# Reordering the sync engine's per-slot DMA work (gate store, gate spread, z store) and retiming the tile load in the software pipeline

A Trainium2 kernel in raw Bass, reviewed for correctness before it was run.

## The reference

~~~python
import numpy as np
import jax
import jax.numpy as jnp
def _softmax(x, axis=-1):
    return jax.nn.softmax(x, axis=axis)
def _gelu(x):
    return jax.nn.gelu(x, approximate=True)
def _silu(x):
    return jax.nn.silu(x)
def _sigmoid(x):
    return jax.nn.sigmoid(x)
def _layernorm(x, axis=-1, eps=1e-05):
    m = jnp.mean(x, axis=axis, keepdims=True)
    v = jnp.var(x, axis=axis, keepdims=True)
    return (x - m) / jnp.sqrt(v + eps)
def _scatter_add(tgt, idx, src, axis=0):
    return tgt.at[idx].add(src)
def _segment_sum(src, seg, n):
    return jax.ops.segment_sum(src, seg, n)
kernel_name = 'mk_metaformer_d1_conv_nchw128_r2_715e45'
def setup_inputs(seed: int=0):
    np.random.seed(seed)
    _w = jnp.asarray
    def _rec_inputs():
        import jax
        import jax.numpy as jnp
        _gk = jax.random.key(seed)
        x = -9.26e-05 + 0.9999 * jax.random.normal(jax.random.fold_in(_gk, 1), (8, 64, 96, 96), jnp.float32)
        return x
    x = _rec_inputs()
    def _L0_conv_setup():
        import jax, jax.numpy as jnp
        import numpy as np
        SP = 4
        HEADS = 8
        SHIFTS = (0, 2)
        def _rel_pos_index(sp):
            coords = np.stack(np.meshgrid(np.arange(sp), np.arange(sp), indexing='ij'))
            coords = coords.reshape(2, -1)
            rel = coords[:, :, None] - coords[:, None, :]
            rel = rel.transpose(1, 2, 0).astype(np.int64)
            rel[..., 0] += sp - 1
            rel[..., 1] += sp - 1
            rel[..., 0] *= 2 * sp - 1
            return rel.sum(-1)
        def _window_attend(xh, qkv_w, lepe_w, bias, sp, heads, scale):
            B, c, H, W = xh.shape
            hd = c // heads
            h, w = (H // sp, W // sp)
            qkv = jnp.einsum('oi,bihw->bohw', qkv_w, xh)
            q, k, v = jnp.split(qkv, 3, axis=1)
            lepe = jax.lax.conv_general_dilated(v, lepe_w, (1, 1), 'SAME', feature_group_count=c)
            def part(t):
                t = t.reshape(B, hd, heads, h, sp, w, sp)
                t = t.transpose(0, 3, 5, 2, 4, 6, 1)
                return t.reshape(B * h * w, heads, sp * sp, hd)
            q, k, v, lepe = map(part, (q, k, v, lepe))
            attn = jnp.einsum('nhqc,nhkc->nhqk', q * scale, k) + bias[None]
            attn = jax.nn.softmax(attn, axis=-1)
            out = jnp.einsum('nhqk,nhkc->nhqc', attn, v) + lepe
            out = out.reshape(B, h, w, heads, sp, sp, hd)
            out = out.transpose(0, 6, 3, 1, 4, 2, 5).reshape(B, c, H, W)
            return out
        key = jax.random.key(seed)
        k1, k2, k3, k4 = jax.random.split(key, 4)
        x = jax.random.normal(k1, (8, 64, 96, 96), dtype=jnp.float32)
        qkv_w = jax.random.normal(k2, (96, 32), dtype=jnp.float32) * 0.05
        lepe_w = jax.random.normal(k3, (32, 1, 3, 3), dtype=jnp.float32) * 0.05
        bias_table = jax.random.normal(k4, (49, 8), dtype=jnp.float32) * 0.02
        return {'x': x, 'qkv_w': qkv_w, 'lepe_w': lepe_w, 'bias_table': bias_table}
    _L0_conv_all = _L0_conv_setup()
    _L0_conv_in = {k: v for k, v in _L0_conv_all.items() if k in ('qkv_w', 'lepe_w', 'bias_table')}
    del _L0_conv_all
    def _L0_ffn_setup():
        import jax, jax.numpy as jnp
        import numpy as np
        B, N, D, C, E, K = (8, 4096, 64, 64, 8, 2)
        key = jax.random.key(seed)
        k0, k1, k2 = jax.random.split(key, 3)
        x = jax.random.normal(k0, (B, N, D), dtype=jnp.float32)
        router_w = jax.random.normal(k1, (D, E), dtype=jnp.float32) * 0.05
        router_b = jnp.zeros((E,), dtype=jnp.float32)
        expert_w = jax.random.normal(k2, (E, D, C), dtype=jnp.float32) * (1.0 / np.sqrt(D))
        expert_b = jnp.zeros((E, C), dtype=jnp.float32)
        return {'x': x, 'router_w': router_w, 'router_b': router_b, 'expert_w': expert_w, 'expert_b': expert_b}
    _L0_ffn_all = _L0_ffn_setup()
    _L0_ffn_in = {k: v for k, v in _L0_ffn_all.items() if k in ('router_w', 'router_b', 'expert_w', 'expert_b')}
    del _L0_ffn_all
    return {'x': x, 'L0_conv_qkv_w': _L0_conv_in['qkv_w'], 'L0_conv_lepe_w': _L0_conv_in['lepe_w'], 'L0_conv_bias_table': _L0_conv_in['bias_table'], 'L0_ffn_router_w': _L0_ffn_in['router_w'], 'L0_ffn_router_b': _L0_ffn_in['router_b'], 'L0_ffn_expert_w': _L0_ffn_in['expert_w'], 'L0_ffn_expert_b': _L0_ffn_in['expert_b']}
def reference(x, L0_conv_qkv_w, L0_conv_lepe_w, L0_conv_bias_table, L0_ffn_router_w, L0_ffn_router_b, L0_ffn_expert_w, L0_ffn_expert_b):
    import jax
    import jax.numpy as jnp
    def _L0_conv_ref(x, qkv_w, lepe_w, bias_table):
        import jax, jax.numpy as jnp
        import numpy as np
        SP = 4
        HEADS = 8
        SHIFTS = (0, 2)
        def _rel_pos_index(sp):
            coords = np.stack(np.meshgrid(np.arange(sp), np.arange(sp), indexing='ij'))
            coords = coords.reshape(2, -1)
            rel = coords[:, :, None] - coords[:, None, :]
            rel = rel.transpose(1, 2, 0).astype(np.int64)
            rel[..., 0] += sp - 1
            rel[..., 1] += sp - 1
            rel[..., 0] *= 2 * sp - 1
            return rel.sum(-1)
        def _window_attend(xh, qkv_w, lepe_w, bias, sp, heads, scale):
            B, c, H, W = xh.shape
            hd = c // heads
            h, w = (H // sp, W // sp)
            qkv = jnp.einsum('oi,bihw->bohw', qkv_w, xh)
            q, k, v = jnp.split(qkv, 3, axis=1)
            lepe = jax.lax.conv_general_dilated(v, lepe_w, (1, 1), 'SAME', feature_group_count=c)
            def part(t):
                t = t.reshape(B, hd, heads, h, sp, w, sp)
                t = t.transpose(0, 3, 5, 2, 4, 6, 1)
                return t.reshape(B * h * w, heads, sp * sp, hd)
            q, k, v, lepe = map(part, (q, k, v, lepe))
            attn = jnp.einsum('nhqc,nhkc->nhqk', q * scale, k) + bias[None]
            attn = jax.nn.softmax(attn, axis=-1)
            out = jnp.einsum('nhqk,nhkc->nhqc', attn, v) + lepe
            out = out.reshape(B, h, w, heads, sp, sp, hd)
            out = out.transpose(0, 6, 3, 1, 4, 2, 5).reshape(B, c, H, W)
            return out
        B, C, H, W = x.shape
        c = C // 2
        hd = c // HEADS
        scale = hd ** (-0.5)
        idx = _rel_pos_index(SP)
        bias = bias_table[idx.reshape(-1)].reshape(SP * SP, SP * SP, HEADS)
        bias = bias.transpose(2, 0, 1)
        results = []
        for s in SHIFTS:
            xs = jnp.roll(x, (-s, -s), axis=(1, 2)) if s > 0 else x
            halves = (xs[:, :c], xs[:, c:])
            outs = [_window_attend(xh, qkv_w, lepe_w, bias, SP, HEADS, scale) for xh in halves]
            if s > 0:
                outs = [jnp.roll(o, (s, s), axis=(1, 2)) for o in outs]
            results.append(jnp.concatenate(outs, axis=1))
        return results[0] + results[1]
    def _L0_ffn_ref(x, router_w, router_b, expert_w, expert_b):
        import jax, jax.numpy as jnp
        import numpy as np
        B, N, D, C, E, K = (8, 4096, 64, 64, 8, 2)
        router_probs = jax.nn.softmax(x @ router_w + router_b, axis=-1)
        top_p, top_i = jax.lax.top_k(router_probs, K)
        top_p = top_p / jnp.sum(top_p, axis=-1, keepdims=True)
        expert_out = jnp.einsum('bnd,edc->bnec', x, expert_w) + expert_b
        gathered = jnp.take_along_axis(expert_out, top_i[..., None], axis=2)
        return jnp.einsum('bnk,bnkc->bnc', top_p, gathered)
    def _gn(v, G=32, eps=1e-05):
        B_, C_, H_, W_ = v.shape
        g = v.reshape(B_, G, C_ // G, H_, W_)
        m = jnp.mean(g, axis=(2, 3, 4), keepdims=True)
        s = jnp.var(g, axis=(2, 3, 4), keepdims=True)
        return ((g - m) / jnp.sqrt(s + eps)).reshape(v.shape)
    def _ln_c(v, eps=1e-06):
        m = jnp.mean(v, axis=1, keepdims=True)
        s = jnp.var(v, axis=1, keepdims=True)
        return (v - m) / jnp.sqrt(s + eps)
    def _ln_t(v, eps=1e-05):
        m = jnp.mean(v, axis=-1, keepdims=True)
        s = jnp.var(v, axis=-1, keepdims=True)
        return (v - m) / jnp.sqrt(s + eps)
    def _to_tokens(v):
        B_, C_, H_, W_ = v.shape
        return v.reshape(B_, C_, H_ * W_).transpose(0, 2, 1)
    def _from_tokens(t, like):
        B_, C_, H_, W_ = like.shape
        return t.transpose(0, 2, 1).reshape(B_, C_, H_, W_)
    x = x + _L0_conv_ref(_ln_c(x), L0_conv_qkv_w, L0_conv_lepe_w, L0_conv_bias_table)
    t = _to_tokens(x)
    t = t + _L0_ffn_ref(_ln_t(t), L0_ffn_router_w, L0_ffn_router_b, L0_ffn_expert_w, L0_ffn_expert_b)
    x = _from_tokens(t, x)
    return x
_drawn_inputs = setup_inputs
def setup_inputs(seed=0):
    import zlib
    import numpy as np
    out = dict(_drawn_inputs(seed))
    spreads = {'L0_ffn_router_b': (0.0, 0.1), 'L0_ffn_expert_b': (0.0, 0.1)}
    factors = {'L0_conv_bias_table': 2.965}
    for name, (base, spread) in spreads.items():
        noise = np.random.default_rng([zlib.crc32(name.encode()), seed]).standard_normal(out[name].shape)
        drawn = base * np.exp(spread * noise) if base else spread * noise
        out[name] = jnp.asarray(drawn.astype(out[name].dtype))
    for name, factor in factors.items():
        out[name] = (out[name] * factor).astype(out[name].dtype)
    return out
~~~

## The kernel before

This version passed the check below.

Parts that the change does not touch are left out, as marked.

~~~python
from contextlib import ExitStack
import numpy as np
import concourse.bass as bass
from concourse import mybir
FP32 = mybir.dt.float32
BF16 = mybir.dt.bfloat16
ALU = mybir.AluOpType
ACT = mybir.ActivationFunctionType
AX = mybir.AxisListType
B, C, H, W = 8, 64, 96, 96
CH = C // 2
HEADS, HD = 8, 4
SP = 4
TOK = SP * SP
E = 8
ROLL = 2
STRIPS = H // SP
SPX = SP * W
WIN = W // SP
UW = 8
UNITS = WIN // UW
UPX = UW * TOK
KEYS = 4 * TOK
UK = UW * KEYS
PADW = W + 2
TSLOT = 2 * UNITS
TBLK = SPX // 128
GE = 2 * E
N_UNIT, N_STRIP, N_TILE = B * STRIPS * UNITS, B * STRIPS, B * STRIPS // 2
IMT = STRIPS // 2
LN1_EPS, LN2_EPS = 1e-6, 1e-5
POOL_TAPS = 3
LAG = dict(
    centre=0, variance=1, store_xn=2, load_strips=9, value=11, query_key=12,
    spread_k=13, turn_v=14, place_bias=15, spread_v=17, score=16, shift=17,
    turn_p=19, product=20, divide=23,
    tap_products=15, pool_taps=16, taps=19, add_taps=24,
    store_z=24, load_tile=33, y_first=37, y_second=38, tile_sum=39, tile_variance=40, router=41, logits=42,
    take_logits=43, gates=45, gap_exp=46, turn_gates=47, pair_yn=47, store_gates=48, spread_gates=49,
    expert_bias=52, products=53, experts=54, tile_out=56)
PERIOD = STRIPS * UNITS
DEPTH = LAG["tile_out"]
HEAD = -(-DEPTH // PERIOD) * PERIOD
PAIRS = E // 2
PRODUCT_AT = {(0, 1): 0, (1, 0): 1, (1, 1): 2, (2, 0): 3}
EXPERT_AT = {(0, 0): 0, (1, 0): 1, (1, 1): 2, (2, 0): 3}
class Slot:
    def __init__(self, number, turn=None):
        self.n, self.turn = number, turn
    def _item(self, lag, span, total):
        at = self.n - LAG[lag]
        if self.turn is None and not 0 <= at // span < total:
            return None
        k = at // span
        return (k if self.turn is None else self.turn * (PERIOD // span) + k), k
    def unit(self, lag):
        return self._item(lag, 1, N_UNIT)
    def strip(self, lag):
        return self._item(lag, UNITS, N_STRIP) if (self.n - LAG[lag]) % UNITS == 0 else None
    def in_strip(self, lag):
        got = self._item(lag, UNITS, N_STRIP)
        return got and (*got, (self.n - LAG[lag]) % UNITS)
    def tile(self, lag):
        return self._item(lag, TSLOT, N_TILE) if (self.n - LAG[lag]) % TSLOT == 0 else None
    def in_tile(self, lag):
        got = self._item(lag, TSLOT, N_TILE)
        return got and (*got, (self.n - LAG[lag]) % TSLOT)
    def image(self, r, per_image):
        return r // per_image if self.turn is None else self.turn + r // per_image
    def later(self, residue, least):
        assert self.turn is None or residue >= least
        return residue >= least
def strips_to(s, count):
    return min(count, N_STRIP) if s.turn is None else count
def tiles_to(s, count):
    return min(count, N_TILE) if s.turn is None else count
def units_to(s, count):
    return min(count, N_UNIT) if s.turn is None else count
def pipeline(eng, body):
    turns = (N_UNIT - HEAD) // PERIOD - 1
    for n in range(HEAD):
        body(Slot(n))
    with eng.Fori(0, turns) as turn:
        for n in range(HEAD, HEAD + PERIOD):
            body(Slot(n, turn))
    for n in range(HEAD + turns * PERIOD, N_UNIT + DEPTH + 1):
        body(Slot(n))
def _constants():
    p = np.arange(128)
    g = p // CH
    o32 = np.arange(CH)[None, :]
    same64 = (p[:, None] // C == p[None, :] // C).astype(np.float32)
    parts = {
        "ident": np.eye(128),
        "centre": np.eye(128) - same64 / C,
        "mean": same64 / C,
        "mask_q": ((p[:, None] // 16 & 1) == np.arange(2)[None, :]) * HD ** -0.5,
        "ones": (g[:, None] == o32 // 16 * 2 + o32 // 2 % 2) & (p[:, None] // TOK % 2 == o32 % 2),
        "rank": np.tile(E - np.arange(E), (128, 1)),
        "eps1": np.full((128, 1), LN1_EPS),
        "eps2": np.full((128, 1), LN2_EPS),
    }
    return {name: a.astype(np.float32) for name, a in parts.items()}
def _place(parts):
    at, cols = {}, 0
    for name, a in parts.items():
        at[name] = (cols, a.shape[1])
        cols += a.shape[1]
    return at, cols
CONSTS = _constants()
TABLE_AT, TABLE_COLS = _place({**CONSTS, "wq": CONSTS["ident"], "wk": CONSTS["ident"], "wv": CONSTS["ident"],
                               "wo": CONSTS["ident"], "taps": np.zeros((128, 9)), "bias": np.zeros((128, KEYS)),
                               "router": np.zeros((128, GE)), "router_bias": np.zeros((128, 1)),
                               "experts": np.zeros((128, E // 2 * C)), "expert_bias": np.zeros((128, 128))})
def tile_channels():
    return [half * CH + h * HEADS + c * 2 + y for c in range(4) for h in range(HD) for half in range(2) for y in range(2)]
def lay_tables(qkv_w, lepe_w, bias_table, router_w, router_b, expert_w, expert_b):
    t = np.zeros((128, TABLE_COLS), np.float32)
    def put(name, rows, col, value):
        at, n = TABLE_AT[name]
        t[:, at:at + n][rows, col] = value
    for name, a in CONSTS.items():
        put(name, slice(0, 128), slice(0, a.shape[1]), a)
    for g in range(4):
        roll, half = g // 2, g % 2
        rows = slice(g * CH, (g + 1) * CH)
        for h in range(HD):
            for m in range(HEADS):
                a, b, y = m // 4, m // 2 % 2, m % 2
                for part, name in ((0, "wq"), (1, "wk")):
                    put(name, rows, g * CH + a * 16 + h * 4 + m % 4, qkv_w[part * CH + h * HEADS + m])
                here = (h - 1) % HD if roll and a and b else h
                one = qkv_w[2 * CH + here * HEADS + m]
                put("wv", rows, g * CH + h * 8 + y * 4 + b * 2 + a, one)
# ... lines 135 to 145 left out
    for half in range(2):
        rows = slice(half * C, (half + 1) * C)
        put("router", rows, slice(half * E, (half + 1) * E), router_w[order])
        for p in range(E // 2):
            put("experts", rows, slice(p * C, (p + 1) * C), expert_w[2 * p + half][np.ix_(order, order)])
# ... lines 151 to 153 left out
def metaformer_block(nc, x, x_tile, tables, out):
    ctx = ExitStack()
    with ctx:
        def sb(name, shape, dt=FP32):
            return ctx.enter_context(nc.sbuf_tensor(name, shape, dt))
        def sem(name):
            return ctx.enter_context(nc.semaphore(name))
        def sems(name):
            return [sem(name + "0"), sem(name + "1")]
        z = nc.dram_tensor("z", [B, 128, H * W], FP32, kind="Internal").ap()
        xn = nc.dram_tensor("xn", [B, C, H, W], FP32, kind="Internal").ap()
        gate_rows = nc.dram_tensor("gate_rows", [2, GE, SPX], FP32, kind="Internal").ap()
# ... lines 166 to 198 left out
        logitT = sb("logitT", [GE, SPX])
        logits = sb("logits", [128, TBLK * GE])
        gate_tmp = sb("gate_tmp", [128, 5, TBLK * GE])
        gate_vec = sb("gate_vec", [128, 6, TBLK * 2])
        gateT = sb("gateT", [GE, 2, SPX])
        gate_wide = sb("gate_wide", [128, PAIRS, 2, SPX])
        yn_pair = sb("yn_pair", [128, 2, 2, SPX])
        gx = sb("gx", [128, 2, 2, SPX])
        y_out = sb("y_out", [128, 2, SPX])
        banks = [ctx.enter_context(nc.psum_tensor(f"bank{n}", [128, 512], FP32)) for n in range(8)]
# ... lines 209 to 216 left out
        k_spread, v_spread, spread_cleared = sems("k_spread"), sems("v_spread"), sem("spread_cleared")
        banks_written, bias_made, bias_placed = sem("banks_written"), sem("bias_made"), sem("bias_placed")
        score_made, max_made, shifted = sem("score_made"), sem("max_made"), sem("shifted")
        exp_made, probT_made, pv_made = sem("exp_made"), sem("probT_made"), sem("pv_made")
        log_made, inv_made, picked = sem("log_made"), sem("inv_made"), sem("picked")
        tap_made, pool_lepe_made, lepe_step, fin_made = (
            sem("tap_made"), sem("pool_lepe_made"), sem("lepe_step"), sem("fin_made"))
        z_stored, tile_loaded, out_stored = sems("z_stored"), sems("tile_loaded"), sems("out_stored")
        y_step, y_made = sem("y_step"), sem("y_made")
        fc_made, fc_saved, fsq_made, fvar_made = sem("fc_made"), sem("fc_saved"), sem("fsq_made"), sem("fvar_made")
        fln_made, frstd_made, yn_made = sem("fln_made"), sem("frstd_made"), sem("yn_made")
        logitT_made, logitT_saved, logit_made = sem("logitT_made"), sem("logitT_saved"), sem("logit_made")
        logit_saved, gap_made, gap_exp, gate_step = (
            sem("logit_saved"), sem("gap_made"), sem("gap_exp"), sem("gate_step"))
        yn_paired = sems("yn_paired")
        gates_made, gateT_made, gateT_saved = sem("gates_made"), sem("gateT_made"), sem("gateT_saved")
        gate_stored, gate_spread = sems("gate_stored"), [sem(f"gate_spread{p}") for p in range(PAIRS)]
        gx_made, expert_made, y_out_made = sem("gx_made"), sem("expert_made"), sem("y_out_made")
        passed = sem("passed")
        def wait_alone(eng, signal, count):
            eng.wait_ge(signal, count)
            eng.sem_inc(passed, 1)
        def windows(rows):
            return rows.rearrange("p (r n w) -> p n r w", r=SP, w=SP)
        def by_window(flat):
            return flat.rearrange("p (n r w) -> p n r w", r=SP, w=SP)
        def vrows(r, dr, dw):
            at = (r % STRIPS) * (SP * PADW) + (dr + 1) * PADW
            return vpad[:, at:at + SP * PADW].rearrange("p (r w) -> p r w", w=PADW)[:, :, dw + 1:dw + 1 + W]
        def per_row(flat):
            return flat.rearrange("p (r j) -> p r j", j=TOK)
        def over_keys(vec):
            return vec.unsqueeze(2).broadcast_to([128, UW * 4, TOK])
        LOGITS_AT = SPX
        MM = nc.tensor.matmul
        N_SPREAD_CLEARED = 2
        XS_DMAS, TILE_DMAS, K_DMAS, V_DMAS, GATE_DMAS = 5, 10, 8, 16, 2
        block = ctx.enter_context(nc.Block())
        @block.sync
        def _(sp):
            sp.dma_start(table[:, :], tables).then_inc(table_loaded, 16)
            x_flat, xt_flat = x.rearrange("b c r w -> b c (r w)"), x_tile.rearrange("b c r w -> b c (r w)")
            xn_flat = xn.rearrange("b c r w -> b c (r w)")
            out_flat = out.rearrange("b c r w -> b c (r w)")
            def load_x(r, im):
                for half in range(2):
                    at = (r % IMT * (2 * SP) + half * SP) * W
                    sp.dma_start(xa[half * C:(half + 1) * C, r % 2, :],
                                 x_flat[bass.ds(im, 1)][:, :, at:at + SPX].rearrange("b c n -> c (b n)"))\
                        .then_inc(x_loaded[r % 2], 16)
            load_x(0, 0)
            def slot(s):
                ahead = s.n + 5
                if ahead % TSLOT == 0 and (s.turn is not None or ahead // TSLOT < N_TILE):
                    r = ahead // TSLOT
                    k = r if s.turn is None else s.turn * IMT + r
                    if r % IMT == 2:
                        wait_alone(sp, xn_stored[r % 2], k // 2 * 32)
                    load_x(r, s.image(r, IMT))
                if ti := s.tile("store_xn"):
                    k, r = ti
                    wait_alone(sp, xn_made, k + 1)
                    im = bass.ds(s.image(r, IMT), 1)
                    for half in range(2):
                        at = (r % IMT * (2 * SP) + half * SP) * W
                        sp.dma_start(xn_flat[im][:, :, at:at + SPX].rearrange("b c n -> c (b n)"),
                                     xa[half * C:(half + 1) * C, r % 2, :]).then_inc(xn_stored[r % 2], 16)
                if ti := s.tile("load_strips"):
                    k, r = ti
                    if r % IMT == 0:
                        wait_alone(sp, xn_stored[r % 2], (k // 2 + 1) * 32)
                    if r % IMT < IMT - 1:
                        wait_alone(sp, xn_stored[(r + 1) % 2], ((k + 1) // 2 + 1) * 32)
                    if s.later(r, 2):
                        wait_alone(sp, k_made, (k - 1) * 2)
                    im, ring, t = bass.ds(s.image(r, IMT), 1), r % 2, r % IMT
                    def put(rows, at, src_c, row, n):
                        sp.dma_start(xs[rows, 2 * ring:2 * ring + 2, :].rearrange("p a n -> p (a n)")[:, at * W:(at + n) * W],
                                     xn_flat[im][:, src_c, row * W:(row + n) * W]
                                     .rearrange("b c n -> c (b n)")).then_inc(xs_loaded[ring], 16)
                    put(slice(0, C), 0, slice(0, C), t * (2 * SP), 2 * SP)
                    for c_to, c_from, nch in ((0, ROLL, C - ROLL), (C - ROLL, 0, ROLL)):
                        rows, src = slice(C + c_to, C + c_to + nch), slice(c_from, c_from + nch)
                        put(rows, 0, src, t * (2 * SP) + ROLL, 2 * SP - ROLL)
                        put(rows, 2 * SP - ROLL, src, (t * (2 * SP) + 2 * SP) % H, ROLL)
                if st := s.strip("store_z"):
                    k, r = st
                    wait_alone(sp, fin_made, k + 1)
                    here = slice(r % STRIPS * SPX, (r % STRIPS + 1) * SPX)
                    sp.dma_start(z[bass.ds(s.image(r, STRIPS), 1)][:, :, here].rearrange("b c n -> c (b n)"),
                                 fin[:, r % 2, :]).then_inc(z_stored[r % 2], 16)
                if ti := s.tile("load_tile"):
                    k, r = ti
                    if s.turn is None:
                        last = min(2 * k + 4, N_STRIP)
                        counts = [(last + 1) // 2, last // 2]
                    else:
                        counts = [k + 2, k + 2]
                    for p in range(2):
                        wait_alone(sp, z_stored[p], counts[p] * 16)
                    if s.later(r, 2):
                        wait_alone(sp, y_made, k - 1)
                    t = (r + 1) % IMT
                    im = bass.ds(s.image(r, IMT), 1)
                    z_of = z[im].rearrange("b (c l q) n -> l b c q n", c=4, l=2)
                    def put_x(half):
                        at = (t * (2 * SP) + half * SP) * W
                        sp.dma_start(xt[half * C:(half + 1) * C, r % 2, :], xt_flat[im][:, :, at:at + SPX]
                                     .rearrange("b c n -> c (b n)")).then_inc(tile_loaded[r % 2], 16)
                    def put_z(dst, half, roll, c_to, c_from, n, at, row, rows):
                        part = half * C + c_to * TOK
                        sp.dma_start(dst[part:part + n * TOK, r % 2, at * W:(at + rows) * W],
                                     z_of[roll][:, c_from:c_from + n, :, row * W:(row + rows) * W]
                                     .rearrange("b c q n -> c q (b n)")).then_inc(tile_loaded[r % 2], 16)
                    def put_rolled(half, at, row, rows):
                        put_z(z2t, half, 1, 1, 0, 3, at, row, rows)
                        put_z(z2t, half, 1, 0, 3, 1, at, row, rows)
                    for half in range(2):
                        put_x(half)
                        put_z(z0t, half, 0, 0, 0, 4, 0, t * (2 * SP) + half * SP, SP)
                    put_rolled(0, 0, (t * (2 * SP) + H - ROLL) % H, ROLL)
                    put_rolled(0, ROLL, t * (2 * SP), SP - ROLL)
                    put_rolled(1, 0, t * (2 * SP) + SP - ROLL, SP)
                if ti := s.tile("store_gates"):
                    k, r = ti
                    wait_alone(sp, gateT_saved, k + 1)
                    if s.later(r, 2):
                        for p in range(PAIRS):
                            wait_alone(sp, gate_spread[p], (k - 1) * (GATE_DMAS * 16))
                    sp.dma_start(gate_rows[r % 2], gateT[:, r % 2, :]).then_inc(gate_stored[r % 2], 16)
                if (ti := s.in_tile("spread_gates")) and ti[2] < PAIRS:
                    k, r, p = ti
                    if p == 0:
                        wait_alone(sp, gate_stored[r % 2], (k // 2 + 1) * 16)
                    if s.later(r, 1):
                        wait_alone(sp, gx_made, (k - 1) * PAIRS + p + 1)
                    by_expert = gate_rows[r % 2].rearrange("(f p e) n -> e p f n", f=2, e=2)
                    for odd in range(2):
                        sp.dma_start(gate_wide[odd * C:(odd + 1) * C, p, :, :],
                                     by_expert[odd, p].unsqueeze(0).broadcast_to([C, 2, SPX]))\
                            .then_inc(gate_spread[p], 16)
                if ti := s.tile("tile_out"):
                    k, r = ti
                    wait_alone(sp, y_out_made, k + 1)
                    t = (r + 1) % IMT
                    im = bass.ds(s.image(r, IMT), 1)
                    for half in range(2):
                        sp.dma_start(out_flat[im][:, :, (t * (2 * SP) + half * SP) * W:(t * (2 * SP) + half * SP + SP) * W]
                                     .rearrange("b c n -> c (b n)"), y_out[half * C:(half + 1) * C, r % 2, :])\
                            .then_inc(out_stored[r % 2], 16)
            pipeline(sp, slot)
            for p in range(2):
                sp.wait_ge(out_stored[p], N_TILE // 2 * 32)
        @block.gpsimd
        def _(pool):
            G = nc.gpsimd
            G.memset(kx[:, :, :, :].rearrange("p a c n -> p (a c n)"), 0.0).then_inc(spread_cleared, 1)
            G.memset(vx[:, :, :, :, :].rearrange("p a c b n -> p (a c b n)"), 0.0).then_inc(spread_cleared, 1)
            pool.wait_ge(spread_cleared, N_SPREAD_CLEARED)
            def slot(s):
                if st := s.strip("spread_k"):
                    k, r = st
                    wait_alone(pool, k_saved, k + 1)
                    if s.later(r, 2):
                        wait_alone(pool, score_made, (k - 1) * UNITS)
                    for m in range(4):
                        for at, to in ((0, C), (C, 0)):
                            pool.dma_start(kx[to + m:to + C:4, r % 2, m, :], k_sb[at + m:at + C:4, r % 2, :])\
                                .then_inc(k_spread[r % 2], 16)
                if st := s.strip("spread_v"):
                    k, r = st
                    wait_alone(pool, vt_made, k + 1)
                    if s.later(r, 2):
                        wait_alone(pool, pv_made, (k - 1) * UNITS)
                    for g in range(4):
                        for x in range(2):
                            for odd in range(2):
                                to, at = g * CH + x * TOK, g * CH + odd * TOK
                                col = g // 2 * 16 + g % 2 * 2 + x
                                pool.dma_start(vx[to:to + TOK, r % 2, col:col + 13:4, odd, :],
                                               vt[at:at + TOK, r % 2, x::2, :, :].rearrange("p h n k -> p h (n k)"))\
                                    .then_inc(v_spread[r % 2], 16)
                if ti := s.tile("pair_yn"):
                    k, r = ti
                    wait_alone(pool, yn_made, k + 1)
                    if s.later(r, 2):
                        wait_alone(pool, gx_made, (k - 1) * PAIRS)
                    for half in range(2):
                        for to in range(2):
                            pool.dma_start(yn_pair[to * C:(to + 1) * C, r % 2, half, :],
                                           yn[half * C:(half + 1) * C, r % 2, :]).then_inc(yn_paired[r % 2], 16)
                if st := s.in_strip("pool_taps"):
                    k, kr, j = st
                    if j:
                        pool.wait_ge(tap_made, k * POOL_TAPS + (j + 1))
                        if j > 1:
                            pool.wait_ge(pool_lepe_made, k * (POOL_TAPS - 1) + (j - 1))
                        G.tensor_tensor(lepe_p[:, kr % 2, :], lepe_p[:, kr % 2, :], tap_sb[:, j - 1, :],
                                        ALU.add).then_inc(pool_lepe_made, 1)
            pipeline(pool, slot)
        @block.tensor
        def _(pe):
            pe.wait_ge(table_loaded, 16)
            for p in range(2):
                MM(bank_s[p][:, :], const("ident"), table[:, 0:UK], start=True, stop=True).then_inc(banks_written, 1)
            def slot(s):
                ex = s.in_tile("experts")
                def expert(place):
                    p = ex and EXPERT_AT.get((ex[2], place))
                    if p is None:
                        return
                    k, r, _ = ex
                    pe.wait_ge(gx_made, k * PAIRS + (p + 1))
                    for half in range(2):
                        last = MM(bank_f[half * C:(half + 1) * C, 0:SPX], const("experts")[:, p * C:(p + 1) * C], gx[:, p % 2, half, :],
                                  start=False, stop=(p == PAIRS - 1), skip_group_check=True)
                    last.then_inc(expert_made, 1)
                if u := s.unit("score"):
                    n, r = u
                    k, kr, j = s.in_strip("score")
                    if j == 0:
                        pe.wait_ge(k_spread[kr % 2], (k // 2 + 1) * (K_DMAS * 16))
                        pe.wait_ge(q_saved, (k + 1) * 2)
                    wait_alone(pe, bias_placed, n + 1)
                    for w in range(UW):
                        win = j * UW + w
# ... lines 443 to 449 left out
                if ti := s.tile("turn_gates"):
# ... lines 451 to 457 left out
                if ti := s.tile("variance"):
                    k, r = ti
                    pe.wait_ge(sq_made, k + 1)
                    if s.later(r, 2):
                        pe.wait_ge(k_saved, 2 * k - 3)
                    MM(bank_p[1][:, 0:SPX], const("mean"), sq[:, r % 2, :], start=True, stop=True).then_inc(var_made, 1)
                if st := s.strip("value"):
# ... lines 465 to 468 left out
                    if ti := s.tile("router"):
# ... lines 470 to 474 left out
                if st := s.strip("query_key"):
                    k, r = st
                    if ti := s.tile("logits"):
# ... lines 478 to 487 left out
                if ti := s.tile("logits"):
                    k, r = ti
                    if s.later(r, 1):
                        pe.wait_ge(gateT_saved, k)
                    wait_alone(pe, logitT_saved, k + 1)
                    for blk in range(TBLK):
# ... lines 494 to 496 left out
                if u := s.unit("product"):
# ... lines 498 to 500 left out
                    if j == 0:
                        pe.wait_ge(v_spread[kr % 2], (k // 2 + 1) * (V_DMAS * 16))
                        if s.later(kr, 1):
                            pe.wait_ge(picked, k)
                            pe.wait_ge(log_made, k)
# ... lines 506 to 518 left out
                if ti := s.tile("centre"):
                    k, r = ti
                    pe.wait_ge(x_loaded[r % 2], (k // 2 + 1) * 32)
                    if s.later(r, 2):
                        pe.wait_ge(q_saved, (2 * k - 3) * 2)
                    MM(bank_p[0][:, 0:SPX], const("centre"), xa[:, r % 2, :], start=True, stop=True).then_inc(xc_made, 1)
                if ti := s.tile("tile_sum"):
# ... lines 526 to 529 left out
                if ti := s.tile("tile_variance"):
# ... lines 531 to 534 left out
                if ti := s.tile("router"):
                    k, r = ti
                    pe.wait_ge(yn_made, k + 1)
                    pe.wait_ge(v_saved, strips_to(s, 2 * k + 11))
                    MM(bank_p[1][0:GE, 0:SPX], const("router"), yn[:, r % 2, :], start=True, stop=True)\
                        .then_inc(logitT_made, 1)
                if ti := s.tile("expert_bias"):
                    k, r = ti
                    if s.later(r, 1):
                        pe.wait_ge(y_out_made, k)
                    wait_alone(pe, gateT_saved, k + 1)
                    MM(bank_f[:, 0:SPX], const("expert_bias", GE), gateT[:, r % 2, :], start=True, stop=True)
            pipeline(pe, slot)
        @block.scalar
        def _(act):
            S = nc.scalar
            S.preload_act_table_set("natural_log_exp_and_others")
            act.wait_ge(table_loaded, 16)
            act.wait_ge(banks_written, 2)
            S.activation(bias_tile[:, :, :], const("bias").unsqueeze(1).broadcast_to([128, UW, KEYS]),
                         ACT.Copy).then_inc(bias_made, 1)
            act.wait_ge(bias_made, 1)
            act.wait_ge(const_made, 1)
            def slot(s):
                if ti := s.tile("gap_exp"):
                    act.wait_ge(gap_made, ti[0] + 1)
                    S.activation(gate_vec[:, 2, :], gate_vec[:, 2, :], ACT.Exp).then_inc(gap_exp, 1)
                if st := s.strip("divide"):
                    k, r = st
                    act.wait_ge(pv_made, (k + 1) * UNITS)
                    if s.later(r, 2):
                        act.wait_ge(picked, k - 1)
                    S.activation(row_inv[:, r % 2, :], bank_d[:, 0:SPX], ACT.Ln).then_inc(log_made, 1)
                    act.wait_ge(log_made, k + 1)
                    S.activation(row_inv[:, r % 2, :], row_inv[:, r % 2, :], ACT.Exp, scale=-1.0).then_inc(inv_made, 1)
                if ti := s.tile("turn_gates"):
                    k, r = ti
                    act.wait_ge(gateT_made, k + 1)
                    if s.later(r, 2):
                        act.wait_ge(expert_made, (k - 1) * PAIRS)
                    S.activation(gateT[:, r % 2, :], bank_g[0:GE, 0:SPX], ACT.Copy).then_inc(gateT_saved, 1)
                if ti := s.tile("variance"):
                    k, r = ti
# ... lines 578 to 581 left out
                if st := s.strip("value"):
                    k, r = st
                    act.wait_ge(v_made, k + 1)
                    if s.later(r, 2):
                        act.wait_ge(vt_made, k - 1)
                    S.activation(by_window(v_sb[:, r % 2, :]), windows(bank_p[0][:, 0:SPX]), ACT.Copy).then_inc(v_copied, 1)
# ... lines 588 to 594 left out
                if u := s.unit("place_bias"):
                    n, r = u
                    if s.later(r, 2):
                        act.wait_ge(shifted, n - 1)
                    S.activation(bank_s[r % 2][:, :], bias_tile[:, :, :].rearrange("p n k -> p (n k)"),
                                 ACT.Copy).then_inc(bias_placed, 1)
                if st := s.strip("query_key"):
                    k, r = st
                    if s.later(r, 2):
                        act.wait_ge(score_made, (k - 1) * UNITS)
                    act.wait_ge(q_made, k + 1)
# ... lines 606 to 609 left out
                if st := s.strip("query_key"):
                    k, r = st
                    act.wait_ge(k_made, k + 1)
                    if s.later(r, 2):
                        act.wait_ge(k_spread[r % 2], k // 2 * (K_DMAS * 16))
                    S.activation(by_window(k_sb[:, r % 2, :]), windows(bank_p[1][:, 0:SPX]),
                                 ACT.Copy).then_inc(k_saved, 1)
                if ti := s.tile("centre"):
# ... lines 618 to 621 left out
                if st := s.in_strip("tap_products"):
                    k, r, j = st
                    if j == 0 and s.later(r, 2):
                        act.wait_ge(lepe_step, (k - 2) * (9 - POOL_TAPS) + 1)
                    elif j and r:
                        act.wait_ge(pool_lepe_made, (k - 1) * (POOL_TAPS - 1) + j)
                    product = tap_sb[:, j - 1, :] if j else lepe_p[:, r % 2, :]
                    S.activation(product.rearrange("p (r w) -> p r w", w=W), vrows(r, -1, j - 1), ACT.Copy,
                                 scale=lepe_taps[:, j:j + 1]).then_inc(tap_made, 1)
                if ti := s.tile("tile_sum"):
                    k, r = ti
                    act.wait_ge(fc_made, k + 1)
                    if s.later(r, 2):
                        act.wait_ge(yn_paired[r % 2], k // 2 * 64)
                    S.activation(yn[:, r % 2, :], bank_p[1][:, 0:SPX], ACT.Copy).then_inc(fc_saved, 1)
                    S.activation(ysq[:, :], bank_p[1][:, 0:SPX], ACT.Square).then_inc(fsq_made, 1)
                if ti := s.tile("tile_variance"):
# ... lines 639 to 643 left out
                if ti := s.tile("router"):
# ... lines 645 to 650 left out
        def _(dve):
            V = nc.vector
            V.memset(vpad[:, :], 0.0).then_inc(const_made, 1)
            dve.wait_ge(table_loaded, 16)
            GT = TBLK * 2
            def per_e(v):
                return v.rearrange("p (t e) -> p t e", e=E)
            def wide(vec):
                return vec.unsqueeze(2).broadcast_to([128, GT, E])
            rank = const("rank").unsqueeze(1).broadcast_to([128, GT, E])
            one1, one2, tmp, rest2, gates = (gate_tmp[:, k, :] for k in range(5))
            best1, best2, gap, vec, total, inv = (gate_vec[:, k, :] for k in range(6))
            GATE_SPLIT, GATE_STEPS = 12, 17
            def gate_step_of(s, k, r, at):
# ... lines 665 to 668 left out
                else:
                    dve.wait_ge(gate_step, k * (GATE_STEPS - 2) + (at if at < GATE_SPLIT else at - 1))
                if at == 14 and s.later(r, 1):
                    dve.wait_ge(gateT_made, k)
                best, src, hot = (best1, logits[:, :], one1) if at < 6 else (best2, rest2, one2)
                choice = at if at < 5 else at - 6
                if choice == 0:
# ... lines 676 to 684 left out
                elif at == 5:
                    done = V.scalar_tensor_tensor(rest2, one1, -3.0e38, logits[:, :], ALU.mult, ALU.add)
                elif at == 11:
                    done = V.tensor_tensor(gap, best2, best1, ALU.subtract)
# ... lines 689 to 699 left out
            def slot(s):
                working = s.in_tile("gates")
                def gate_work(*steps):
                    if working and working[2] < 2:
                        for at in range(*steps[working[2]]):
                            gate_step_of(s, working[0], working[1], at)
                ex = s.in_tile("products")
                def gate_product(place):
                    p = ex and PRODUCT_AT.get((ex[2], place))
                    if p is None:
                        return
                    k, r, _ = ex
                    dve.wait_ge(gate_spread[p], (k + 1) * (GATE_DMAS * 16))
                    if p == 0:
                        dve.wait_ge(yn_paired[r % 2], (k // 2 + 1) * 64)
                    if r * PAIRS + p >= 2:
                        dve.wait_ge(expert_made, k * PAIRS + p - 1)
                    V.tensor_tensor(gx[:, p % 2, :, :], gate_wide[:, p, :, :], yn_pair[:, r % 2, :, :], ALU.mult)\
                        .then_inc(gx_made, 1)
                def tap(k, r, j):
                    acc = lepe[:, r % 2, :].rearrange("p (r w) -> p r w", w=W)
# ... lines 721 to 742 left out
                if yt := s.tile("tile_out"):
                    k, r = yt
                    dve.wait_ge(expert_made, (k + 1) * PAIRS)
                    if s.later(r, 2):
                        dve.wait_ge(out_stored[r % 2], k // 2 * 32)
                    V.tensor_tensor(y_out[:, r % 2, :], bank_f[:, 0:SPX], y[:, r % 4, :], ALU.add).then_inc(y_out_made, 1)
# ... lines 749 to 753 left out
                if st := s.strip("turn_v"):
                    k, r = st
                    dve.wait_ge(v_copied, k + 1)
                    if s.later(r, 2):
                        dve.wait_ge(v_spread[r % 2], k // 2 * (V_DMAS * 16))
                    V.transpose(vt[:, r % 2, :, :, :].rearrange("p q n k -> p n q k"), v_sb[:, r % 2, :]).then_inc(vt_made, 1)
                if yt := s.tile("y_first"):
                    k, r = yt
                    dve.wait_ge(tile_loaded[r % 2], (k // 2 + 1) * (TILE_DMAS * 16))
                    if s.later(r, 4):
                        dve.wait_ge(y_out_made, k - 3)
                    V.tensor_tensor(y[:, r % 4, :], xt[:, r % 2, :], z0t[:, r % 2, :], ALU.add).then_inc(y_step, 1)
                if yt := s.tile("router"):
# ... lines 767 to 769 left out
                if ti := s.tile("take_logits"):
                    k, r = ti
                    dve.wait_ge(logit_made, k + 1)
                    V.tensor_copy(logits[:, :], bank_g[:, LOGITS_AT:LOGITS_AT + TBLK * GE]).then_inc(logit_saved, 1)
                gate_work((3, 4), (14, 15))
                if yt := s.tile("y_second"):
# ... lines 776 to 778 left out
                if st := s.strip("add_taps"):
                    k, r = st
                    if s.later(r, 2):
                        dve.wait_ge(z_stored[r % 2], k // 2 * 16)
                    dve.wait_ge(lepe_step, (k + 1) * (9 - POOL_TAPS))
# ... lines 784 to 792 left out
                if u := s.unit("turn_p"):
                    n, r = u
                    k, kr, j = s.in_strip("turn_p")
                    dve.wait_ge(exp_made, n + 1)
                    if j == 0 and s.later(kr, 2):
                        dve.wait_ge(pv_made, (k - 1) * UNITS)
                    V.transpose(probT[:, kr % 2, j * UW:(j + 1) * UW, :].rearrange("p n k -> p (n k)"),
# ... lines 800 to 803 left out
                if ti := s.tile("variance"):
# ... lines 805 to 809 left out
def kernel(**inputs):
# ... lines 811 to 824 left out
    args = [nc.dram_tensor(name, a.shape, _mybir.dt.from_np(a.dtype), kind="ExternalInput").ap()
            for name, a in arrays.items()]
    args.append(nc.dram_tensor("out_y", (B, C, H, W), _mybir.dt.float32, kind="ExternalOutput").ap())
# ... lines 828 to 832 left out
~~~

## The change

The sync engine issues its DMAs in program order, so a wait for a z round trip holds up everything behind it. The change puts the gate store and gate broadcast ahead of the z store and tile load within a slot. It also issues the tile load one slot later, so the z stores it depends on have had a slot in which to land. The computation and the semaphore counts are meant to stay as they were.

~~~diff
--- before.py
+++ after.py
@@ -34,9 +34,9 @@
     centre=0, variance=1, store_xn=2, load_strips=9, value=11, query_key=12,
     spread_k=13, turn_v=14, place_bias=15, spread_v=17, score=16, shift=17,
     turn_p=19, product=20, divide=23,
     tap_products=15, pool_taps=16, taps=19, add_taps=24,
-    store_z=24, load_tile=33, y_first=37, y_second=38, tile_sum=39, tile_variance=40, router=41, logits=42,
+    store_z=24, load_tile=34, y_first=37, y_second=38, tile_sum=39, tile_variance=40, router=41, logits=42,
     take_logits=43, gates=45, gap_exp=46, turn_gates=47, pair_yn=47, store_gates=48, spread_gates=49,
     expert_bias=52, products=53, experts=54, tile_out=56)
 PERIOD = STRIPS * UNITS
 DEPTH = LAG["tile_out"]
@@ -298,8 +298,26 @@
                     for c_to, c_from, nch in ((0, ROLL, C - ROLL), (C - ROLL, 0, ROLL)):
                         rows, src = slice(C + c_to, C + c_to + nch), slice(c_from, c_from + nch)
                         put(rows, 0, src, t * (2 * SP) + ROLL, 2 * SP - ROLL)
                         put(rows, 2 * SP - ROLL, src, (t * (2 * SP) + 2 * SP) % H, ROLL)
+                if ti := s.tile("store_gates"):
+                    k, r = ti
+                    wait_alone(sp, gateT_saved, k + 1)
+                    if s.later(r, 2):
+                        for p in range(PAIRS):
+                            wait_alone(sp, gate_spread[p], (k - 1) * (GATE_DMAS * 16))
+                    sp.dma_start(gate_rows[r % 2], gateT[:, r % 2, :]).then_inc(gate_stored[r % 2], 16)
+                if (ti := s.in_tile("spread_gates")) and ti[2] < PAIRS:
+                    k, r, p = ti
+                    if p == 0:
+                        wait_alone(sp, gate_stored[r % 2], (k // 2 + 1) * 16)
+                    if s.later(r, 1):
+                        wait_alone(sp, gx_made, (k - 1) * PAIRS + p + 1)
+                    by_expert = gate_rows[r % 2].rearrange("(f p e) n -> e p f n", f=2, e=2)
+                    for odd in range(2):
+                        sp.dma_start(gate_wide[odd * C:(odd + 1) * C, p, :, :],
+                                     by_expert[odd, p].unsqueeze(0).broadcast_to([C, 2, SPX]))\
+                            .then_inc(gate_spread[p], 16)
                 if st := s.strip("store_z"):
                     k, r = st
                     wait_alone(sp, fin_made, k + 1)
                     here = slice(r % STRIPS * SPX, (r % STRIPS + 1) * SPX)
@@ -336,26 +354,8 @@
                         put_z(z0t, half, 0, 0, 0, 4, 0, t * (2 * SP) + half * SP, SP)
                     put_rolled(0, 0, (t * (2 * SP) + H - ROLL) % H, ROLL)
                     put_rolled(0, ROLL, t * (2 * SP), SP - ROLL)
                     put_rolled(1, 0, t * (2 * SP) + SP - ROLL, SP)
-                if ti := s.tile("store_gates"):
-                    k, r = ti
-                    wait_alone(sp, gateT_saved, k + 1)
-                    if s.later(r, 2):
-                        for p in range(PAIRS):
-                            wait_alone(sp, gate_spread[p], (k - 1) * (GATE_DMAS * 16))
-                    sp.dma_start(gate_rows[r % 2], gateT[:, r % 2, :]).then_inc(gate_stored[r % 2], 16)
-                if (ti := s.in_tile("spread_gates")) and ti[2] < PAIRS:
-                    k, r, p = ti
-                    if p == 0:
-                        wait_alone(sp, gate_stored[r % 2], (k // 2 + 1) * 16)
-                    if s.later(r, 1):
-                        wait_alone(sp, gx_made, (k - 1) * PAIRS + p + 1)
-                    by_expert = gate_rows[r % 2].rearrange("(f p e) n -> e p f n", f=2, e=2)
-                    for odd in range(2):
-                        sp.dma_start(gate_wide[odd * C:(odd + 1) * C, p, :, :],
-                                     by_expert[odd, p].unsqueeze(0).broadcast_to([C, 2, SPX]))\
-                            .then_inc(gate_spread[p], 16)
                 if ti := s.tile("tile_out"):
                     k, r = ti
                     wait_alone(sp, y_out_made, k + 1)
                     t = (r + 1) % IMT
~~~

## The check

The check is the build for the chip, then a run in the instruction-level simulator with its race detector on. The run must end, and the outputs must be finite and agree with the reference within bounds. The ways it can end:

A. it passes
B. a data race: two accesses to the same memory (SBUF, PSUM or DRAM) that nothing orders, a PSUM bank conflict among them
C. a semaphore race: a wait that different increments can meet, or an increment or clear that is not ordered with a wait and can change what the wait sees
D. deadlock or hang: instructions wait on each other for ever, whether the build finds the cycle, the simulator stops, or the run times out
E. NaN or inf turns up in an output or on the way
F. wrong values: finite, but they differ from the reference by more than the check allows
G. a read of memory that was never written or still holds another tile's data, or an access out of bounds
H. the build refuses the kernel: no space, an operand or instruction that the hardware rules do not allow, or a check of the builder such as low-precision accumulation
I. the chip stops the program with an error

## The review, before the run

Constants: UNITS=3, TSLOT=6, PERIOD=72, HEAD=72, turns=6, N_STRIP=192, N_TILE=96. The moved block is textually identical, so what can break is program order on the sync engine and the new `load_tile=34`.

**Tile load against z stores.** Tile k loads at slot 34+6k. Strip s is stored at 24+3s, so strip 2k+3 goes out at 33+6k and strip 2k+4 at 36+6k. Exactly 2k+4 strips are issued before the load, k+2 per parity. That is what `counts = [k + 2, k + 2]` asks for. The straight-line form `min(2 * k + 4, N_STRIP)` stops at 192 for k=94 and 95.

The wait asks for every increment issued so far, so no later store can make it pass early. The Trainium skill's DMA page warns of that fault when DMAs in flight share a semaphore. The strips read are at most 2r+3. At r%12=11 the wrap reads rows 94 and 95, plus strips 0 and 1, of the same image, all stored by then. `z` has a plane per image and is never rewritten.

**Loop bookkeeping.** At lag 33 the loop's load slots were 75..141, giving r=7..18. At lag 34 they are 76..142, again r=7..18. The head covers k=0..6, the loop ends at k=78, and the tail starts at n=508 with k=79. The last load is at n=604, below 633. `s.later(r, 2)` still holds in the loop.

**xt, z0t, z2t reuse.** `wait_alone(sp, y_made, k - 1)` covers tile k-2, finished by `y_second` at slot 26+6k. `y_first` at 37+6k waits for all ten DMAs: two for x, two for z0 and six rolled. The load of k+2 cannot start until `y_made` covers tile k, so `tile_loaded` is unambiguous.

**Gate store.** At 48+6k it waits for `gateT_saved`, made by the scalar engine at 47+6k. It waits on all four `gate_spread` semaphores before overwriting `gate_rows[r % 2]`. Tile k-1's spread is already issued by then. It could start only after `gx_made` for tile k-2's same pair, which itself needed tile k-2's full spread count. Its increments therefore cannot satisfy the wait for k-2. The scalar engine's reuse of `gateT` waits on `expert_made`, which follows from the products, the spread and the gate store.

**Gate spread.** Slots are 49..52+6k. The wait `(k - 1) * PAIRS + p + 1` needs products from slots 47, 48, 48 and 49+6k, so `gate_wide[:, p]` is free. `gate_stored` is awaited at p=0 with a full count. None of these DMAs needs the `fin_made`, `z_stored` or `y_made` waits that used to come first.

**Deadlock.** This place deserves the least trust, because gate waits now stand ahead of `store_z` and `load_tile`. Gate waits in slot n need vector or scalar work from slot n-1 or earlier. That work needs sync work from its own slot or earlier: `add_taps` for strip s at 24+3s waits for the store at 18+3s, and `y_first` follows its load by three slots. `store_z` in slot n already waited for slot-n vector work. No cycle closes.

**Waits omitted through program order.** `load_x` waits on `xn_stored` only at `r % IMT == 2`. Otherwise it relies on `load_strips` of tile r-3, at slot 6r-9 against 6r-5. Neither moved. `load_strips` still precedes the gate block and carries its own waits.

**Other checks.** `fin` reuse is guarded by `z_stored` in `add_taps`, with every earlier same-parity store counted. `tile_out` still follows `y_out_made`, and the final waits are unchanged. PSUM banks, compute instructions, shapes, dtypes and initialisation are untouched, so numerics cannot change unless ordering breaks. The moved code binds its own `k`, `r` and `p`; the load helpers are called at once, with their own values.

The shorter distance from tile load to `y_first` can cost time, but a semaphore covers it.

Chances: A 94%, B 2%, C 1%, D 2%, E 0%, F 0.5%, G 0.3%, H 0.2%, I 0%.

Forecast: A.

## The result

The version passed the check.

## An earlier try

An earlier version of this change failed with a data race:

~~~text
RaceCondition: Single-core race (core 0)
READ(z) without proper synchronization with prior op WRITE(z) that updates z_stored1 to 32, but this READ only waited on z_stored1 >= 16. Both are SDMA packets (numbered per (queue, engine) ring, over the whole run, in the order their producers registered them): prior is packets on HWDGE queue of SP (qSPDynamicHW) engines 0,1,2,3,4,5,6,7,8,9,10,11,12,13,14,15 (#55 on engine 0); current is packets on HWDGE queue of SP (qSPDynamicHW) engines 0,1,2,3 (#59 on engine 0): the two DMAs spray these bytes over their engines differently (or the simulator does not know which engine moves which byte of on [cut]
Prior Instruction I-147 :  SP DMACopy out=[dt.float32@z_set+1152:[[9216, 128], [1, 384]]] in=[dt.float32@fin_set+384:[[768, 128], [1, 384]]] queue=qSPDynamicHW mode=Copy oob_is_err=True cce_op=AluOpType.bypass single_packet=False ant_dge_precooked=True  update:S[z_stored1]+=16
[cut]
~~~

From that version to this one:

~~~diff
--- before.py
+++ after.py
@@ -29,19 +29,19 @@
 N_UNIT, N_STRIP, N_TILE = B * STRIPS * UNITS, B * STRIPS, B * STRIPS // 2
 IMT = STRIPS // 2
 LN1_EPS, LN2_EPS = 1e-6, 1e-5
 POOL_TAPS = 3
 LAG = dict(
     centre=0, variance=1, store_xn=2, load_strips=9, value=11, query_key=12,
     spread_k=13, turn_v=14, place_bias=15, spread_v=17, score=16, shift=17,
     turn_p=19, product=20, divide=23,
     tap_products=15, pool_taps=16, taps=19, add_taps=24,
-    store_z=24, load_tile=33, y_first=37, y_second=38, tile_sum=39, tile_variance=40, router=41, logits=42,
+    store_z=24, load_tile=34, y_first=37, y_second=38, tile_sum=39, tile_variance=40, router=41, logits=42,
     take_logits=43, gates=45, gap_exp=46, turn_gates=47, pair_yn=47, store_gates=48, spread_gates=49,
     expert_bias=52, products=53, experts=54, tile_out=56)
 PERIOD = STRIPS * UNITS
 DEPTH = LAG["tile_out"]
 HEAD = -(-DEPTH // PERIOD) * PERIOD
 PAIRS = E // 2
 PRODUCT_AT = {(0, 1): 0, (1, 0): 1, (1, 1): 2, (2, 0): 3}
 EXPERT_AT = {(0, 0): 0, (1, 0): 1, (1, 1): 2, (2, 0): 3}
 class Slot:
@@ -319,20 +319,25 @@
                             .then_inc(gate_spread[p], 16)
                 if st := s.strip("store_z"):
                     k, r = st
                     wait_alone(sp, fin_made, k + 1)
                     here = slice(r % STRIPS * SPX, (r % STRIPS + 1) * SPX)
                     sp.dma_start(z[bass.ds(s.image(r, STRIPS), 1)][:, :, here].rearrange("b c n -> c (b n)"),
                                  fin[:, r % 2, :]).then_inc(z_stored[r % 2], 16)
                 if ti := s.tile("load_tile"):
                     k, r = ti
-                    wait_alone(sp, z_stored[0], (k + 2 if r % IMT < IMT - 1 else k + 1) * 16)
-                    wait_alone(sp, z_stored[1], (k + 1) * 16)
+                    if s.turn is None:
+                        last = min(2 * k + 4, N_STRIP)
+                        counts = [(last + 1) // 2, last // 2]
+                    else:
+                        counts = [k + 2, k + 2]
+                    for p in range(2):
+                        wait_alone(sp, z_stored[p], counts[p] * 16)
                     if s.later(r, 2):
                         wait_alone(sp, y_made, k - 1)
                     t = (r + 1) % IMT
                     im = bass.ds(s.image(r, IMT), 1)
                     z_of = z[im].rearrange("b (c l q) n -> l b c q n", c=4, l=2)
                     def put_x(half):
                         at = (t * (2 * SP) + half * SP) * W
                         sp.dma_start(xt[half * C:(half + 1) * C, r % 2, :], xt_flat[im][:, :, at:at + SPX]
                                      .rearrange("b c n -> c (b n)")).then_inc(tile_loaded[r % 2], 16)
~~~

## Which parts matter

Each of these was run through the same check:

- the change without its part at lines 38 to 38 (from `store_z=24, load_tile=33, y_first=37, y_second=38, tile_sum=39, tile_v`) of the kernel before: passed the check
- the change without its part at lines 302 to 302 (from `if st := s.strip("store_z"):`) of the kernel before: deadlocked ("DeadlockException: Deadlock detected! / simulate(): machine quiescent with 15 timeline(s) still parked — deadlock: /   core 0 I-25082: parked on SemWait { wait: SyncWait { sync_type: semaphore, id: 134, ant_name: Some("shifted"), wait_mode: sem_ge_imm, wait_value: Some(38), wait_reg: None }, receive_overhead_ns: 8 }")
- the change without its part at lines 340 to 357 (from `if ti := s.tile("store_gates"):`) of the kernel before: failed with a data race ("RaceCondition: Single-core race (core 0) / WRITE(gate_rows) without proper synchronization with prior op WRITE(gate_rows) that updates gate_stored0 to 16, but this WRITE only waited on gate_stored0 >= 0. Both are SDMA packets (numbered per (queue, engine) ring, over the whole run, in the order their producers registered them): prior is packets on HWDGE queue of SP (qSPDynamicHW) engines 0,1,2,3,4,5,6,7,8,9,10,11,12,13,14,15 (#108 on engine 0); current is packets on HWDGE queue of SP (qSPDynamicHW) engines 0,1,2,3,4,5,6,7,8,9,10,11,12,13,14,15 (#110 on en")

## Why

**z between store and load.** Strip s is stored in slot 24+3s and tile k is loaded in slot 34+6k. Strips 0 to 2k+3 have therefore been issued when the load comes. Strip 2k+3 goes out one slot earlier, at 33+6k, and strip 2k+4 only at 36+6k. The loop's `counts = [k + 2, k + 2]` asks for all 2k+4 of them.

In the straight-line parts `last = min(2 * k + 4, N_STRIP)` gives the same number and holds tile 95 at 192 strips. An unclamped k+2 there would ask for 97 stores per parity where only 96 exist, and would hang (not run).

The earlier try shows the slip. Its `wait_alone(sp, z_stored[1], (k + 1) * 16)` gives 16 at tile 0. Tile 0's second half reads rows 12 to 15, which is strip 3, the second odd strip, and that needs 32. The tool names exactly this: `z_stored1 >= 16` against a write that updates it to 32, at `z_set+1152`, which is 3 × 384.

Counting the sync engine's DMAs from zero makes the strip 3 store #55. The z0 load of half 1 is the fourth DMA after it, #59. Both numbers match the message. Being issued later on the same queue did not help: the write used engines 0 to 15 and the read engines 0 to 3. The Trainium skill's page "DMA: Bandwidth & Descriptors" also says that a shared engine or queue does not order a dependent DMA.

**The lag.** It is not what makes the version correct. With the new order and `load_tile=33` the check passed. In that form `store_z` stands before `load_tile` in the same slot, so 2k+4 strips are issued all the same.

**The moved block.** The new position matters only where slots coincide.
- The gate store (48+6k) now precedes the z store of strip 8+2k.
- The spread of pair 2 (51+6k) precedes the z store of strip 9+2k.
- The spread of pair 3 (52+6k) precedes the load of tile k+3.

Each gate wait looks back. The gate store needs `gateT_saved` from slot 47+6k. Spread p needs tile k-1's product p, made in slots 47, 48, 48 and 49+6k. The tile k+3 that waits behind pair 3 is first used by `y_first` at 55+6k. Had the spread waited on `k * PAIRS + p + 1`, it would have waited for a product that itself waits for that spread, and hung (not run).

**A move, neither copy nor deletion.** With the block left in both places, tile 0's gate row is stored twice in slot 48 with no wait on `gate_stored`. By the same count these are #108 and #110, with the z store of strip 8 between them, and the race detector reports that pair.

With the block in neither place, nothing shown increments `gate_spread`. In slot 53 the vector engine reaches `dve.wait_ge(gate_spread[p], (k + 1) * (GATE_DMAS * 16))` for tile 0 and stops. Slot 54 of the scalar engine has `act.wait_ge(shifted, n - 1)` with n = 39, so 38, which is the value the tool reports. This fits if the vector engine raises `shifted` and in slot 53 does so before that wait; those lines are left out, and only one of the 15 parked timelines is printed.

**Not settled.** The old order with `load_tile=34` was not run. No timing is shown, so whether the reordering gains speed is open.

## On a chip

The race detector reported no race in the simulator, but no run on a chip is shown. The Trainium skill's page "DMA: Bandwidth & Descriptors" says that DMAs on one queue may finish their writes out of order, so a chip relies on the full-count waits, which the code has for z and the gate rows. Nothing shown tells whether the change is faster there.

## The review in hindsight

The forecast was right. The deciding step was "Exactly 2k+4 strips are issued before the load, k+2 per parity", checked against `counts`. That is the number the earlier try had one store short for the odd strips. The review also asked the right question of the moved block, whether each gate wait needs only work from an earlier slot, and answered it with slot numbers that hold.

The review did not work out at which slots the moved block actually meets `store_z` or `load_tile`, which would have shown how narrow the reordering is. It also did not note that a lag of 33 gives the same strip count, a point with which the run without the lag change agrees. Neither omission affects the conclusion.

## What to carry to other kernels

When a DMA queue's program is reordered or a stage's lag is changed, recount how many producers have been issued at the new place. Compare that number with the wait, at the first tile and at the clamped last one. Place in the same queue did not protect the read: a wait one store short was reported as a race. A moved block must appear exactly once, and each of its waits should be met by work from slots that do not depend on what now follows it.
